# A change to a kernel

A Trainium2 kernel in raw Bass. Each change is traced through the code before it is run; then its result is given, and at the end why.

## The inputs

From the reference program:

~~~python
kernel_name = 'mk_metaformer_d1_conv_nchw256_r2_008c9d'
~~~

The reference program's inputs, by name, type and shape:

~~~text
x: float32 [4, 128, 32, 32]
L0_conv_qkv_cmp_w: float32 [128, 384]
L0_conv_qkv_cmp_b: float32 [384]
L0_conv_qkv_slc_w: float32 [128, 384]
L0_conv_qkv_slc_b: float32 [384]
L0_conv_cmpk_w1: float32 [2048, 256]
L0_conv_cmpk_b1: float32 [256]
L0_conv_cmpk_w2: float32 [256, 128]
L0_conv_cmpk_b2: float32 [128]
L0_conv_cmpv_w1: float32 [2048, 256]
L0_conv_cmpv_b1: float32 [256]
L0_conv_cmpv_w2: float32 [256, 128]
L0_conv_cmpv_b2: float32 [128]
L0_conv_pos_embed: float32 [1, 16, 128]
L0_conv_win_qkv_w: float32 [128, 384]
L0_conv_win_qkv_b: float32 [384]
L0_conv_win_proj_w: float32 [128, 128]
L0_conv_win_proj_b: float32 [128]
L0_conv_win_bias_table: float32 [169, 4]
L0_conv_proj_cmp_w: float32 [128, 128]
L0_conv_proj_cmp_b: float32 [128]
L0_conv_proj_slc_w: float32 [128, 128]
L0_conv_proj_slc_b: float32 [128]
L0_conv_gate_w1: float32 [128, 32]
L0_conv_gate_b1: float32 [32]
L0_conv_gate_w2: float32 [32, 3]
L0_conv_gate_b2: float32 [3]
L0_ffn_Wr: float32 [128, 8]
L0_ffn_br: float32 [8]
L0_ffn_ln_g: float32 [8, 128]
L0_ffn_ln_b: float32 [8, 128]
L0_ffn_W1: float32 [8, 128, 512]
L0_ffn_b1: float32 [8, 512]
L0_ffn_W2: float32 [8, 512, 128]
L0_ffn_b2: float32 [8, 128]
~~~

## The kernel

This version passes the check below. Parts that the changes do not touch are left out, as marked.

~~~python
import concourse.bass as bass
from concourse import mybir
import itertools
from contextlib import ExitStack
F32 = mybir.dt.float32
U32 = mybir.dt.uint32
ALU = mybir.AluOpType
ACT = mybir.ActivationFunctionType
AX = mybir.AxisListType
B, C, H, W = 4, 128, 32, 32
# ... lines 11 to 16 stand in the diff
NPOS = KS * KS
NBH = (H - KS) // 2 + 1
NB = NBH * NBH
M0, M1 = 128, NB - 128
# ... lines 21 to 26 left out
NQ = 4
# ... lines 28 to 40 left out
NRING = 3
PSLOT = 6
O_LAG = 6
# ... lines 44 to 52 left out
NTILE = [2 * len(g) * N // 128 + E - 1 for g in BATCH]
# ... lines 54 to 62 left out
TSTEP = 24
# ... lines 64 to 92 left out
ROW_GB, ROW_BR = ROW_STEP + TSTEP, ROW_STEP + TSTEP + 3
ROW_BASE1 = ROW_BR + E
NROW = ROW_BASE1 + E
def psum_plan():
    plan, uses = {}, [0] * 8
    def put(bank, name):
        plan[name] = (bank, uses[bank])
        uses[bank] += 1
    def around(banks):
        turn = itertools.cycle(banks)
        def fill(*names):
            for name in names:
                put(next(turn), name)
        return fill
    def scores(s, t, b):
        for i in range(HEADS):
            put(i, f"S{s}{t}{i}@{b}")
    def turned(s, t, b):
        for k in range(2):
            put(4 + k, f"T{s}{t}{'ab'[k]}@{b}")
# ... lines 113 to 124 stand in the diff
                scores("c", t + 1, b)
            extra(*compressed_extras(b, t))
            if t >= NT + 1:
                put(0, f"SW{t - NT - 1}@{b}")
        extra = around((4, 5, 6, 7))
        if h < B:
            put(3, f"mk@{h}")
# ... lines 132 to 195 left out
    return ([f"fh{k}"] if 0 <= k - H_LAG < NALL else []) + [f"fx{k}"]
def compressed_extras(b, t):
# ... lines 198 to 207 stand in the diff
        names += [f"{n}@{prev}" for n in before_it.get(t, ())]
        names += [f"{n}@{b}" for n in late_head.get(t, ())]
    return names + [f"{n}@{b}" for n in own.get(t, ())]
# ... lines 211 to 220 left out
def build(nc, x, wqkv_c, wqkv_s, wqkv_w, w1k, w1v, w2k, w2v, gate_w1, gate_w2, projs, wr, fw1, fw2, fb1,
          fgb, fb2, bias_tab, cols_d, rows_d, ident_d, bias_d, before_d, pad_d, xs_d, z_d, t_d, out):
    plan, fills = psum_plan()
    with ExitStack() as ctx:
# ... lines 225 to 231 left out
        w1_sb = sb("w1_sb", [128, E * WPK])
# ... lines 233 to 238 left out
        gw2_sb = sb("gw2_sb", [128, NQ * 3])
# ... lines 240 to 242 left out
        before = sb("before", [128, 128])
# ... lines 244 to 246 left out
        rows = sb("rows", [128, NROW])
# ... lines 248 to 250 left out
        def col(name, p0=0, p1=128):
            return cols[p0:p1, COL[name]:COL[name] + 1]
        x_sb = sb("x_sb", [128, N])
# ... lines 254 to 270 left out
        hk = sb("hk", [128, 2, NB])
        hv = sb("hv", [128, 2, NB])
        r_gh = sb("r_gh", [128, N])
        gh = r_gh
# ... lines 275 to 277 left out
        b1k = sb("b1k", [128, 2])
# ... lines 279 to 287 left out
        PT = R[:, 0:2 * HEADS * PSLOT * 128].rearrange("p (a h n) -> p a h n", a=2, h=HEADS)
# ... lines 289 to 304 left out
        g_cmp, g_win = wx_room[:, 0:N], wx_room[:, N:2 * N]
# ... lines 306 to 339 left out
        mv = sb("mv", [128, NT, 2])
# ... lines 341 to 345 left out
        ge = sb("ge", [128, NT, 3])
# ... lines 347 to 378 left out
        w2_in, win_in, tail_in, ffn_in = sem("w2_in"), sem("win_in"), sem("tail_in"), sem("ffn_in")
# ... lines 380 to 384 left out
        xwin_ready = sem("xwin_ready")
# ... lines 386 to 394 left out
        xt_ready, xn_ready = sem("xt_ready"), sem("xn_ready")
# ... lines 396 to 409 left out
        def bank(name):
            k = plan[name][0]
            return ps[:, 512 * k:512 * k + 512]
        def filled(name):
            k, n = plan[name]
            return bank_full[k], n + 1
        def copied(name):
            k, n = plan[name]
            return bank_read[k], n + 2
        def full_sem(name):
            return bank_full[plan[name][0]]
        def read_sem(name):
            return bank_read[plan[name][0]]
# ... lines 423 to 439 left out
        def _(sp):
            sp.dma_start(x_sb[:, :], x[0, :, :]).then_inc(x_in, 16)
            sp.dma_start(ident[:, :], ident_d).then_inc(const_in, 16)
            sp.dma_start(cols[:, :], cols_d).then_inc(const_in, 16)
            sp.dma_start(rows[:, :], rows_d[0, :].partition_broadcast(128)).then_inc(const_in, 16)
# ... lines 445 to 451 left out
            sp.dma_start(w1k_sb, w1k.rearrange("(c s) n -> c s n", s=NPOS)).then_inc(wk_in, 16)
            sp.dma_start(w1v_sb, w1v.rearrange("(c s) n -> c s n", s=NPOS)).then_inc(wv_in, 16)
# ... lines 454 to 464 left out
            sp.dma_start(x_sb[:, :], x[1, :, :]).then_inc(x_in, 16)
            for b in range(B):
                if b + 2 < B:
                    sp.wait_ge(*filled(f"xt1@{b + 1}"))
                    sp.dma_start(x_sb[:, :], x[b + 2, :, :]).then_inc(x_in, 16)
# ... lines 470 to 472 left out
                for i in range(SEL_SP):
                    idx = sp.value_load(topc[0:1, i:i + 1], min_val=0, max_val=NBLK - 1)
                    sp.dma_start(xg[:, i, :], xblk[:, bass.ds(idx, 1), :].rearrange("p a s -> p (a s)")).then_inc(xg_in, 16)
                if b + 2 == B:
                    sp.wait_ge(*copied(f"mk@{b + 1}"))
                    sp.wait_ge(*copied(f"mv@{b + 1}"))
                    sp.dma_start(fw_sb[:, :, 0:HF], fw1.rearrange("e p n -> p e n")).then_inc(ffn_in, 16)
                    for c in range(HC):
                        sp.dma_start(fw_sb[:, :, W1X + C * c:W1X + C * c + C],
                                     fw2[:, C * c:C * c + C, :].rearrange("e p n -> p e n")).then_inc(ffn_in, 16)
                    sp.dma_start(fw_sb[:, :, O_B1:O_B1 + HC], fb1).then_inc(ffn_in, 16)
# ... lines 484 to 540 left out
        def _(pool):
# ... lines 542 to 545 left out
            gp.memset(gw2_sb[:, :], 0.0).then_inc(zeroed, 1)
# ... lines 547 to 549 left out
            for q in range(NQ):
                pool.dma_start(gw2_sb[GH * q:GH * q + GH, 3 * q:3 * q + 3], gate_w2).then_inc(win_in, 16)
# ... lines 552 to 554 left out
            def second_inverse_root(k, b):
                inverse_root(k)
                pool.wait_ge(rstd_ready, k + 1)
                gp.tensor_tensor(var2[:, 0, :], rstd[:, :], mv[:, :, 1], ALU.mult).then_inc(rstd2_step, 1)
# ... lines 559 to 561 left out
                gp.tensor_scalar(var2[:, 0, :], var2[:, 1, :], EPS_T, None, ALU.add).then_inc(rstd2_step, 1)
                pool.wait_ge(rstd2_step, 4 * b + 3)
                gp.tensor_tensor(rstd2[:, :], var2[:, 0, :], minus_half[:, :], ALU.pow).then_inc(rstd2_step, 1)
            def windows_of_image(h):
                pool.wait_ge(*copied(f"xh0@{h}"))
                pool.wait_ge(*copied(f"xh1@{h}"))
                if h > 0:
                    pool.wait_ge(*filled(f"vw{NVW - 1}@{h - 1}"))
                    pool.wait_ge(*filled(f"qw{len(WPARTS) - 1}@{h - 1}"))
# ... lines 571 to 665 left out
        def _(act):
            sc = nc.scalar
            def copy_out(name, dst, src=None, bias=None, scale=1.0):
# ... lines 669 to 674 left out
                ins.then_inc(read_sem(name), 1)
            def image_by_tokens(h, i):
                copy_out(f"xt{i}@{h}", x_tok[h % 2][:, 4 * i:4 * i + 4, :].rearrange("p t c -> p (t c)"))
# ... lines 678 to 685 left out
            def router_input(b, i):
                copy_out(f"tt{i}@{b}", xtT[:, 512 * i:512 * i + 512])
            def window_queries(b, i):
                dst, n = wparts(qwT, i)
                copy_out(f"qw{i}@{b}", dst, bank(f"qw{i}@{b}")[:, 0:n], bias=col("bq_w"))
            def window_values(b, g):
# ... lines 692 to 698 left out
                last.then_inc(read_sem(name), 1)
            def window_keys(h, i):
                name = f"kw{i}@{h}"
                act.wait_ge(*filled(name))
                for k, (mask, bias) in enumerate((("even", "bk_we"), ("odd", "bk_wo"))):
                    dst, n = wparts(kbdw[:, k, :], i)
                    last = sc.activation(dst, bank(name)[:, 0:n], ACT.Identity, bias=col(bias), scale=col(mask))
# ... lines 706 to 716 stand in the diff
                    last = sc.activation(hk[:, a, :], hk[:, a, :], ACT.Gelu, bias=b1k[:, a:a + 1])
                last.then_inc(hk_ready, 1)
            def gate_hidden(h):
                name = f"gh@{h}"
# ... lines 721 to 727 stand in the diff
                    if h % 2 == 0:
                        act.wait_ge(max_ready, 2 * (b * 2 * NT + (NT if s == "s" else 0) + t) + h // 2 + 1)
                    name = f"S{s}{t}{h}@{b}"
                    total = Z[:, t % NRING, h:h + 1] if s == "c" else Zs[:, t, h:h + 1]
                    sc.activation(Pb[t % NRING][:, h, 0:m], bank(name)[:, 0:m], ACT.Exp,
                                  bias=nmx[:, t % NRING, h:h + 1], accum_out=total).then_inc(read_sem(name), 1)
            def second_chunk(b, s, t, m1):
                name = f"T{s}{t}b@{b}"
                act.wait_ge(*filled(name))
                dst = PT[0:m1, 1, :, 128 * (t % PSLOT):128 * (t % PSLOT) + 128]
                src = bank(name)[0:m1, :].rearrange("p (h n) -> p h n", h=HEADS)
                if s == "c":
                    sc.activation(dst, src, ACT.Copy, accum_out=impacc[0:m1, 1, t:t + 1]).then_inc(read_sem(name), 1)
                else:
                    sc.activation(dst, src, ACT.Copy).then_inc(read_sem(name), 1)
            def second_pay(b):
                act.wait_ge(xn_ready, b + 1)
                sc.activation(pay[:, 1, :, 0:C], pay[:, 0, :, 0:C], ACT.Copy).then_inc(pay2_ready, 1)
            def second_weight(b):
                act.wait_ge(ldif_ready, b + 1)
                sc.activation(ldif[:, 1, :], ldif[:, 0, :], ACT.Exp).then_inc(lexp_ready, 1)
            def opening():
# ... lines 750 to 757 left out
                    queries(f"qc{i}@0", qT, i, 0)
# ... lines 759 to 768 stand in the diff
            def gates_by_rows(b):
                name = f"gb@{b}"
# ... lines 771 to 773 left out
            def compressed_tiles(b):
                h, prev = b + 1, b - 1
                for t in range(NT + F_LAG):
                    if t < NT:
                        exps(b, "c", t, NB)
                    if 0 <= t - C_LAG < NT:
                        second_chunk(b, "c", t - C_LAG, M1)
# ... lines 781 to 788 stand in the diff
                        for i in range(2):
                            router_input(prev, i)
                    if t == 3:
                        if h < B:
                            for i in range(2):
                                image_by_tokens(h, i)
                        if prev >= 0:
                            second_pay(prev)
# ... lines 797 to 806 stand in the diff
                            for i in range(2):
# ... lines 808 to 822 stand in the diff
                    if t == 10:
                        window_values(b, 2)
                        window_values(b, 3)
                        gates_by_channels(b, "gw", g_win)
            def window_stage(b):
                h = b + 1
                for g in range(NGRP + OW_LAG):
# ... lines 830 to 836 left out
                    if 0 <= g - PW_LAG < NGRP:
                        for p in pairs_of(g - PW_LAG):
# ... lines 839 to 841 left out
                            sc.activation(ptw[0:WTOK, p % 4, :, 0:np_],
                                          bank(name)[0:WTOK, :].rearrange("p (h n) -> p h n", h=HEADS)[:, :, 0:np_],
                                          ACT.Copy).then_inc(read_sem(name), 1)
            def selected_tiles(b):
                h = b + 1
                for t in range(NT + F_LAG):
# ... lines 848 to 853 left out
                    if t == O_LAG:
# ... lines 855 to 861 stand in the diff
                    if t == NT + 1 and h < B:
# ... lines 863 to 881 left out
            def expert_step(k):
# ... lines 883 to 890 left out
                for c in range(HC):
                    last = sc.activation(hT(n)[:, 128 * c:128 * c + 128], bank(f"fh{k}")[:, C * c:C * c + C], ACT.Gelu,
                                         bias=wx(n)[:, O_B1 + c:O_B1 + c + 1])
                last.then_inc(read_sem(f"fh{k}"), 1)
# ... lines 895 to 923 left out
        def _(dve):
# ... lines 925 to 943 left out
            def row_variances(eps):
# ... lines 945 to 948 left out
                ve.tensor_scalar(vpe[:, :], mv[:, :, 1], eps, None, ALU.add).then_inc(var_ready, 1)
# ... lines 950 to 956 left out
            def window_keys(h, i):
                name = f"kw{i}@{h}"
                dve.wait_ge(*filled(name))
                for k, mask in enumerate(("even", "odd")):
# ... lines 961 to 973 stand in the diff
            def gates(h):
                dve.wait_ge(gate_exp_ready, h + 1)
                link(ve.tensor_scalar(ge[:, :, :], ge[:, :, :], 1.0, None, ALU.add))
                ve.reciprocal(gtok[:, :, :], ge[:, :, :]).then_inc(gates_ready, 1)
                dve.wait_ge(gates_ready, h + 1)
# ... lines 979 to 986 left out
            def branch_output(b, s, i):
                name, scale = f"O{s}{i}@{b}", f"{'gc' if s == 'c' else 'zs'}{i}@{b}"
                dst, by = (ocT, g_cmp) if s == "c" else (osT, z_slc)
                dve.wait_ge(*copied(scale))
                dve.wait_ge(*filled(name))
                ve.tensor_tensor(dst[:, 512 * i:512 * i + 512], bank(name), by[:, 512 * i:512 * i + 512], ALU.mult)\
                  .then_inc(read_sem(name), 1)
# ... lines 994 to 1007 left out
            def first_chunk(b, s, t):
                name = f"T{s}{t}a@{b}"
                dve.wait_ge(*filled(name))
                dst = PT[:, 0, :, 128 * (t % PSLOT):128 * (t % PSLOT) + 128]
                src = bank(name).rearrange("p (h n) -> p h n", h=HEADS)
                if s == "c":
                    ve.tensor_scalar(dst, src, 1.0, None, ALU.mult, ALU.add,
                                     accum_out=impacc[:, 0, t:t + 1]).then_inc(read_sem(name), 1)
                else:
                    ve.tensor_copy(dst, src).then_inc(read_sem(name), 1)
            def window_scores(b, g):
# ... lines 1019 to 1022 left out
                ve.scalar_tensor_tensor(
# ... lines 1024 to 1026 left out
                    op0=ALU.mult, op1=ALU.add).then_inc(read_sem(f"SW{g}@{b}"), 1)
# ... lines 1028 to 1038 left out
            def window_outputs(b, q):
# ... lines 1040 to 1049 left out
                last.then_inc(read_sem(name), 1)
            def top_blocks(b):
                name = f"imp@{b}"
                dve.wait_ge(*filled(name))
                ve.tensor_copy(imprun[0:1, 0, :], bank(name)[0:1, 0:NB]).then_inc(read_sem(name), 1)
# ... lines 1055 to 1086 left out
            def selected_values(b):
                flip(b, 1, "bv_s")
                ve.scalar_tensor_tensor(
                    out=vselT[:, :].rearrange("p (k i) -> p k i", i=NPOS), in0=kflip[:, :, 1, :],
                    scalar=col("m1"), in1=khalf[:, :, :], op0=ALU.mult, op1=ALU.add).then_inc(vselT_ready, 1)
            def image_half(b, j):
# ... lines 1093 to 1096 left out
                ve.tensor_tensor(t_tok[:, q, :].rearrange("p t c -> p (t c)"), bank(name),
                                 x_tok[b % 2][:, q, :].rearrange("p t c -> p (t c)"), ALU.add)\
                  .then_inc(read_sem(name), 1)
                dve.wait_ge(*copied(name))
                row_sums(t_tok, range(HT * j, HT * j + HT), t_ready if j and b + 1 < B else None)
            def router_logits(b):
                name = f"rt@{b}"
                dve.wait_ge(*filled(name))
                ve.tensor_tensor(lg[:, :, :], bank(name)[:, 0:NT * E].rearrange("p (t e) -> p t e", e=E),
                                 rows[:, ROW_BR:ROW_BR + E].unsqueeze(1).to_broadcast([128, NT, E]), ALU.add)\
                  .then_inc(read_sem(name), 1)
# ... lines 1108 to 1126 left out
            def router_counts(b):
# ... lines 1128 to 1136 left out
                ve.tensor_scalar(dest[:, :], dest[:, :], float(N), None, ALU.add).then_inc(dest_ready, 1)
            def ranks(b):
# ... lines 1139 to 1148 left out
                last.then_inc(read_sem(name), 1)
# ... lines 1150 to 1156 left out
            def payload(b):
                dve.wait_ge(xt_ready, b * 2 + 2)
# ... lines 1159 to 1164 left out
            def opening():
                for i in range(2):
                    dve.wait_ge(*copied(f"xt{i}@0"))
# ... lines 1168 to 1170 left out
                for i in range(2):
                    name = f"vc{i}@0"
                    dve.wait_ge(*filled(name))
                    ve.tensor_scalar(vcT[:, 16 * i:16 * i + 16, :].rearrange("p r c -> p (r c)"), bank(name),
                                     col("bv_c"), None, ALU.add).then_inc(read_sem(name), 1)
                window_keys(0, 0)
                window_keys(0, 2)
                dve.wait_ge(*filled("pb"))
                ve.tensor_copy(pos_rows, bank("pb")[:, 0:2 * C]).then_inc(read_sem("pb"), 1)
# ... lines 1180 to 1187 stand in the diff
                    if t < NT:
                        maxima(b, "c", t, NB)
                    if 1 <= t <= NT:
                        divide(b, t - 1)
                    if 0 <= t - C_LAG < NT:
# ... lines 1193 to 1205 stand in the diff
                            dve.wait_ge(*copied(f"xt{i}@{h}"))
                        row_sums(x_tok[h % 2])
# ... lines 1208 to 1211 left out
                    if t == 5 and h < B:
                        if prev >= 0:
                            dve.wait_ge(*filled(f"tt1@{prev}"))
# ... lines 1215 to 1220 stand in the diff
                        branch_output(b, "c", 0)
                    if t == 7 and prev >= 0:
# ... lines 1223 to 1229 left out
            def window_stage(b):
# ... lines 1231 to 1233 left out
                ve.tensor_reduce(impcol[0:M1, 1:2], impacc[0:M1, 1, :], AX.X, ALU.add).then_inc(impcol_ready, 1)
# ... lines 1235 to 1279 left out
            def step(ins):
# ... lines 1281 to 1294 left out
            def table_columns(q):
# ... lines 1296 to 1304 left out
                ve.tensor_tensor(tab[0:m, 1:2], tabf[0:m, 1:2], first, ALU.add).then_inc(tab_columns, 1)
            def table_rows(q):
                m, at_ = NTILE[q], NTILE[0] * q
# ... lines 1308 to 1312 left out
            def expert_step(k):
# ... lines 1314 to 1326 left out
                last.then_inc(read_sem(name), 1)
# ... lines 1328 to 1333 left out
            def result(b, halves):
                k = b % 2
                total = zz[k][0]
                for j in halves:
# ... lines 1338 to 1341 left out
                    ve.tensor_tensor(total[:, q], total[:, q], zz[k][1][:, q], ALU.add).then_inc(sum_half, 1)
                    dve.wait_ge(sum_half, 2 * b + j + 1)
                    ve.tensor_tensor(total[:, q], total[:, q], t_all[b][:, q], ALU.add).then_inc(sum_ready, 1)
# ... lines 1345 to 1392 left out
        def _(pe):
            mm, tr = nc.tensor.matmul, nc.tensor.transpose
            claimed = [0] * 8
            def claim(name):
                k, n = plan[name]
                assert n == claimed[k], (name, n, claimed[k])
                claimed[k] += 1
                pe.wait_ge(bank_read[k], n + 1)
            def transposes(name, srcs, k, m):
                claim(name)
                for j, src in enumerate(srcs):
                    last = tr(bank(name)[0:m, k * j:k * j + k], src, ident[0:k, 0:k])
                last.then_inc(full_sem(name), 1)
            def project(name, weights, rhs, n):
                claim(name)
# ... lines 1408 to 1417 stand in the diff
                    transposes(f"xh{i}@{h}", [xhat_tok[:, 4 * i + j, :] for j in range(4)], 128, 128)
            def block_projection(h, name, k):
# ... lines 1420 to 1422 left out
            def slc_queries(h):
                for i in range(2):
                    project(f"qs{i}@{h}", qkvs_sb[:, 0:C], pixels(i), 512)
            def gate_hidden(h):
# ... lines 1427 to 1431 left out
                last.then_inc(full_sem(name), 1)
            def window_projection(b, name, k, i):
                w0, nw = WPARTS[i]
                project(f"{name}{i}@{b}", qkvw_sb[:, C * k:C * k + C], xwin[:, w0:w0 + nw, 0:WTOK], nw * WTOK)
            def window_values(b, g):
# ... lines 1437 to 1442 left out
                last.then_inc(full_sem(name), 1)
            def key_layer(h, steps_):
                for step in steps_:
                    a, s = divmod(step, NPOS)
                    if step == 0:
                        for i in range(2):
                            pe.wait_ge(*copied(f"kc{i}@{h}"))
                        claim(f"mk@{h}")
                    r, c = divmod(s, KS)
                    last = mm(bank(f"mk@{h}")[:, NB * a:NB * a + NB], w1k_sb[:, s, C * a:C * a + C],
                              kcT[:, r:r + 2 * NBH - 1:2, c:c + 2 * NBH - 1:2],
                              start=(s == 0), stop=(s == NPOS - 1))
                    if step == 2 * NPOS - 1:
                        last.then_inc(full_sem(f"mk@{h}"), 1)
# ... lines 1457 to 1472 stand in the diff
                else:
                    pe.wait_ge(*copied(f"mk@{h}"))
                name = f"k2@{h}"
                claim(name)
# ... lines 1477 to 1492 stand in the diff
                        last = mm(bank(name)[0:m, C * i:C * i + C], hv[:, a, M0 * i:M0 * i + m], w2v_sb[:, a, :],
                                  start=(a == 0), stop=(a == 1))
                last.then_inc(full_sem(name), 1)
            def scores(b, s, t, m):
                q = qT if s == "c" else qTs
                for h in range(HEADS):
                    claim(f"S{s}{t}{h}@{b}")
                pe.nop(nofuse=True)
                for h in range(HEADS):
                    name, p0 = f"S{s}{t}{h}@{b}", HD * h
                    mm(bank(name)[:, 0:m], q[p0:p0 + HD, 128 * t:128 * t + 128], kbd[p0:p0 + HD, 0:m],
                       start=True, stop=True).then_inc(full_sem(name), 1)
            def first_scores(h):
                pe.wait_ge(*copied(f"qc1@{h}"))
                pe.wait_ge(*copied(f"k2@{h}"))
# ... lines 1508 to 1516 left out
            def branch_output(b, s, i, chunks):
# ... lines 1518 to 1529 left out
                last.then_inc(full_sem(name), 1)
            def window_scores(b, g):
# ... lines 1532 to 1535 left out
                for i, p in enumerate(pairs_of(g)):
                    for j, w in enumerate(windows_of(p)):
                        for k in range(2):
# ... lines 1539 to 1542 left out
                            if i == len(pairs_of(g)) - 1 and j == len(windows_of(p)) - 1:
                                last.then_inc(wscore_half if k else full_sem(f"SW{g}@{b}"), 1)
            def window_turns(b, q):
                pe.wait_ge(wprob_ready, b * NGRP + q + 1)
                for i, p in enumerate(pairs_of(q)):
# ... lines 1548 to 1555 left out
                    last.then_inc(full_sem(name), 1)
            def window_outputs(b, q):
# ... lines 1558 to 1567 left out
                last.then_inc(full_sem(name), 1)
            def gates_by_channels(b, which, i):
                pe.wait_ge(gates_ready, b + 1)
                for j in range(2):
                    transposes(f"{which}{j}@{b}", [gtok[:, HT * j + t, i:i + 1].to_broadcast([128, 128]) for t in range(HT)], 128, 128)
# ... lines 1573 to 1577 left out
            def two_branches_by_tokens(b, j):
                if j == 0:
                    pe.wait_ge(*copied(f"gb@{b}"))
# ... lines 1581 to 1585 left out
                for t in range(HT):
                    for i, src in ((0, ocT), (2, owT)):
                        mm(bank(f"pj{j}@{b}")[:, C * t:C * t + C], src[:, 128 * (HT * j + t):128 * (HT * j + t) + 128],
                           proj_sb[:, i, :], start=False, stop=False)
            def third_branch_by_tokens(b, j):
                pe.wait_ge(*copied(f"Os{j}@{b}"))
                for t in range(HT):
# ... lines 1593 to 1602 stand in the diff
                name = f"rt@{b}"
                claim(name)
                pe.nop(nofuse=True)
                for t in range(NT):
                    last = mm(bank(name)[:, E * t:E * t + E], xtT[:, 128 * t:128 * t + 128], wr_sb[:, :],
                              start=True, stop=True)
                last.then_inc(full_sem(name), 1)
            def ranks(b):
                pe.wait_ge(picks_ready, b + 1)
                name = f"rk@{b}"
                claim(name)
                mm(bank(name)[:, 0:NT * E], before[:, :], picks[:, :, :], start=True, stop=False)
                last = mm(bank(name)[:, 0:NT * E], ones[:, :], cum[:, 0:NT, :], start=False, stop=True)
                if last_of_batch(b):
# ... lines 1617 to 1623 stand in the diff
                block_projection(0, "vc", 2)
                block_projection(0, "qc", 0)
                pe.wait_ge(win_in, 16 * (1 + NQ))
                gate_hidden(0)
                pe.wait_ge(xwin_ready, 1)
                for i in range(len(WPARTS)):
                    window_projection(0, "kw", 1, i)
                pe.wait_ge(wk_in, 16)
                claim("pb")
                for i in range(NPOS // 4):
                    for j in range(4):
                        s = 4 * i + j
                        last = mm(bank("pb")[32 * j:32 * j + 32, 0:2 * C], cols[:, COL_POS + s:COL_POS + s + 32],
                                  w1k_sb[:, s, :], start=(i == 0), stop=(i == NPOS // 4 - 1))
                last.then_inc(full_sem("pb"), 1)
                key_layer(0, range(2 * NPOS))
                pe.wait_ge(*copied("pb"))
                claim("pc")
                for a in range(2):
                    last = mm(bank("pc")[:, a:a + 1], pos_rows[:, C * a:C * a + C], col("quads"),
# ... lines 1644 to 1653 stand in the diff
                h, prev = b + 1, b - 1
                for t in range(NT + F_LAG):
                    if 0 <= t - T_LAG < NT:
                        turned_probabilities(b, "c", t - T_LAG, (M0, M1))
# ... lines 1658 to 1698 stand in the diff
                        if prev >= 0:
                            ranks(prev)
                    if t == 10:
                        window_values(b, 2)
                        window_values(b, 3)
                        gates_by_channels(b, "gw", 2)
                    if t + 1 < NT:
                        scores(b, "c", t + 1, NB)
                    if t >= NT + 1:
                        if t == NT + 1:
                            for i in range(len(WPARTS)):
                                pe.wait_ge(*copied(f"qw{i}@{b}"))
                                pe.wait_ge(*copied(f"kw{i}@{b}"))
                            pe.nop(nofuse=True)
                        window_scores(b, t - NT - 1)
            def window_stage(b):
# ... lines 1715 to 1721 left out
                mm(bank(name)[0:1, M0:NB], impcol[0:M1, 1:2], ident[0:M1, 0:M1], start=True, stop=True)\
                    .then_inc(full_sem(name), 1)
                branch_output(b, "c", 1, (M0, M1))
                for g in range(W_EARLY, NGRP + OW_LAG):
# ... lines 1726 to 1741 left out
                    if g == SEL_STEP:
# ... lines 1743 to 1750 left out
                        last.then_inc(full_sem(name), 1)
            def selected_tiles(b):
                h = b + 1
                for t in range(NT + F_LAG):
# ... lines 1755 to 1761 stand in the diff
                        pe.wait_ge(vselT_ready, b + 1)
                        transposes(f"vt@{b}", [vselT[:, 128 * a:128 * a + 128] for a in range(2)], 128, 128)
                    if t == O_LAG + 1:
# ... lines 1765 to 1789 left out
            def table_rows(q):
# ... lines 1791 to 1796 left out
                last.then_inc(full_sem(f"tb{q}"), 1)
            def expert_step(k):
                n = k - H_LAG
                if 0 <= n < NALL:
# ... lines 1801 to 1807 left out
                    last.then_inc(full_sem(f"fh{k}"), 1)
# ... lines 1809 to 1826 left out
                last.then_inc(full_sem(name), 1)
# ... lines 1828 to 1831 left out
            def last_seam_and_experts(b):
                two_branches_by_tokens(b, 1)
                branch_output(b, "s", 1, (128, 128))
                expert_step(STEP_OS)
# ... lines 1836 to 1842 stand in the diff
                        ranks(b)
# ... lines 1844 to 1860 left out
def kernel(**inputs):
# ... lines 1862 to 1866 left out
    def put(name, v):
        v = v.reshape(-1)
        cols[:v.size, COL[name]] = v
# ... lines 1870 to 1873 left out
    for s, k in (("c", "cmp"), ("s", "slc"), ("w", "win")):
        bias = p[f"qkv_{k}_b" if s != "w" else "win_qkv_b"]
# ... lines 1876 to 1891 left out
    put("gate_b1", np.tile(p["gate_b1"], NQ))
# ... lines 1893 to 1902 left out
    rows = np.zeros((1, NROW), np.float32)
# ... lines 1904 to 1910 left out
    biases = np.zeros((HT, 3, HT, C), np.float32)
# ... lines 1912 to 1940 left out
~~~

## The check

Each version is built for the chip and then run in the instruction-level simulator with its race detector on. The run must end, and the outputs must be finite and agree with the reference within bounds. A version can fail by a data race, a semaphore race, a deadlock, NaN or inf, wrong values, a read of memory that it has not written, or a refusal by the build. The simulator fills memory that was never written with NaN and refuses most reads of bytes that still belong to an earlier tile. The race detector takes semaphore waits and drains, with what follows from them, as order. Queue order serves between TensorE's matmuls and transposes, except in the row-tile case below; on another engine it does not order a compute instruction's write after an earlier compute instruction's read, whatever the distance. It also counts as data races, when nothing orders them, two engines on one PSUM bank and 32-partition quadrant, reads included; two matmuls from different row tiles of one tiling mode into one bank and quadrant; and two Pool instructions in which different Q7 cores both read or both write the same 16 partitions, the cores being counted from each operand's start partition. A wait on an engine's compute instruction covers its earlier compute instructions. Most reads of SBUF or PSUM bytes last written under another tensor's name are refused, padding included.

## Change 1, to the kernel above

~~~diff
--- before.py
+++ after.py
@@ -11,6 +11,7 @@
 N = H * W
 NT = N // 128
 HT = NT // 2
+MW_SLOTS = 4
 HEADS, HD = 4, 32
 SCALE = HD ** -0.5
 KS = 4
@@ -113,12 +114,16 @@
     late = around((6, 0, 1, 2, 3, 7, 4, 5))
     every = around(range(8))
     every(*(f"{n}@0" for n in ("xt0", "xt1", "xh0", "xh1", "kc0", "kc1", "vc0", "vc1", "qc0", "qc1", "gh",
-                               "kw0", "kw1", "kw2")), "pb", "mk@0", "pc", "mv@0", "k2@0", "gv@0")
+                               "kw0", "kw1", "kw2")), "pb", "mk@0", "pc", "mv@0", "k2@0")
     scores("c", 0, 0)
     for b in range(B):
         h = b + 1
-        extra = around((6, 7))
+        put(6, f"mw@{b}")
         for t in range(NT + F_LAG):
+            if t == 0:
+                extra = around((7,))
+            if t == MW_SLOTS:
+                extra = around((7, 6))
             if 0 <= t - T_LAG < NT:
                 turned("c", t - T_LAG, b)
             if t + 1 < NT:
@@ -198,10 +203,10 @@
     h, prev = b + 1, b - 1
     following = {3: ("xt0", "xt1"), 6: ("xh0", "xh1"), 8: ("kc0", "kc1"), 9: ("vc0", "vc1")}
     before_it = {2: ("tt0", "tt1"), 3: ("rt",), 9: ("rk",)}
-    late_head = {0: ("gv", "kw0"), 1: ("kw1",), 4: ("kw2",)}
-    own = {1: ("vw0",), 4: ("gc0", "gc1"), 5: ("qs0", "qs1", "qw0"), 6: ("qw1",), 7: ("vw1", "qw2"),
-           8: ("gb",), 10: ("vw2", "vw3", "gw0", "gw1")}
-    names = [f"Oc0@{b}"] if t == O_LAG + 1 else []
+    late_head = {0: ("kw0",), 1: ("kw1",), 4: ("kw2",)}
+    own = {1: ("vw0",), 4: ("qs0", "qs1"), 5: ("gv", "qw0"), 6: ("gc0", "gc1"), 7: ("vw1", "qw1"),
+           8: ("gb", "qw2"), 10: ("vw2", "vw3", "gw0", "gw1")}
+    names = [f"Oc0@{b}"] if t == O_LAG + 1 else [f"gg@{b}"] if t == 0 else []
     if h < B:
         names += [f"{n}@{h}" for n in following.get(t, ())]
     if prev >= 0:
@@ -706,11 +711,16 @@
                 last.then_inc(read_sem(name), 1)
             def key_blocks(h):
                 copy_out(f"k2@{h}", kbd[:, 0:NB], bank(f"k2@{h}")[:, 0:NB], bias=col("b2k"))
-            def hidden_from_bank(name, dst, biases):
+            def hidden_keys_from_bank(h):
+                name = f"mk@{h}"
                 act.wait_ge(*filled(name))
                 for a in range(2):
-                    last = sc.activation(dst[:, a, :], bank(name)[:, NB * a:NB * a + NB], ACT.Gelu, bias=biases[a])
+                    last = sc.activation(hk[:, a, :], bank(name)[:, NB * a:NB * a + NB], ACT.Gelu, bias=b1k[:, a:a + 1])
                 last.then_inc(read_sem(name), 1)
+            def hidden_values(h, a):
+                name = f"{('mv', 'mw')[a]}@{h}"
+                act.wait_ge(*filled(name))
+                sc.activation(hv[:, a, :], bank(name)[:, 0:NB], ACT.Gelu, bias=col(f"b1v{a}")).then_inc(read_sem(name), 1)
             def hidden_keys_in_place(h):
                 act.wait_ge(*copied(f"mk@{h}"))
                 for a in range(2):
@@ -721,7 +731,7 @@
                 act.wait_ge(*filled(name))
                 sc.activation(gh[:, 0:QTOK], bank(name)[:, 0:QTOK], ACT.Gelu, bias=col("gate_b1")).then_inc(read_sem(name), 1)
             def gate_exp(h):
-                act.wait_ge(*copied(f"gv@{h}"))
+                act.wait_ge(*copied(f"gg@{h}"))
                 sc.activation(ge[:, :, :], ge[:, :, :], ACT.Exp, scale=-1.0).then_inc(gate_exp_ready, 1)
             def exps(b, s, t, m):
                 for h in range(HEADS):
@@ -759,10 +769,9 @@
                 gate_hidden(0)
                 window_keys(0, 1)
                 act.wait_ge(*copied("pc"))
-                hidden_from_bank("mk@0", hk, [b1k[:, a:a + 1] for a in range(2)])
-                hidden_from_bank("mv@0", hv, [col(f"b1v{a}") for a in range(2)])
+                hidden_keys_from_bank(0)
+                hidden_values(0, 0)
                 key_blocks(0)
-                gate_exp(0)
             def gates_by_channels(b, which, dst):
                 for i in range(2):
                     copy_out(f"{which}{i}@{b}", dst[:, 512 * i:512 * i + 512])
@@ -781,8 +790,8 @@
                     if t == 0 and prev >= 0:
                         window_keys(b, 0)
                     if t == 1:
+                        gate_exp(b)
                         if prev >= 0:
-                            gate_exp(b)
                             window_keys(b, 1)
                         window_values(b, 0)
                     if t == 2 and prev >= 0:
@@ -797,10 +806,10 @@
                     if t == 4:
                         if prev >= 0:
                             window_keys(b, 2)
-                        gates_by_channels(b, "gc", g_cmp)
-                    if t == 5:
+                        hidden_values(b, 1)
                         for i in range(2):
                             queries(f"qs{i}@{b}", qTs, i, 1)
+                    if t == 5:
                         window_queries(b, 0)
                     if t == 6:
                         if h < B:
@@ -808,15 +817,16 @@
                                 pixels(h, i)
                         if prev >= 0:
                             second_weight(prev)
-                        window_queries(b, 1)
+                        gates_by_channels(b, "gc", g_cmp)
                     if t == 7:
                         window_values(b, 1)
-                        window_queries(b, 2)
+                        window_queries(b, 1)
                     if t == 8:
                         if h < B:
                             for i in range(2):
                                 block_keys(h, i)
                         gates_by_rows(b)
+                        window_queries(b, 2)
                     if t == 9 and h < B:
                         for i in range(2):
                             block_values(h, i)
@@ -855,7 +865,7 @@
                         selected_scales(b, 0)
                     if t == NT and h < B:
                         hidden_keys_in_place(h)
-                        hidden_from_bank(f"mv@{h}", hv, [col(f"b1v{a}") for a in range(2)])
+                        hidden_values(h, 0)
                         gate_hidden(h)
                     if t == NT + 1:
                         selected_scales(b, 1)
@@ -961,13 +971,17 @@
                     dst, n = wparts(kbdw[:, k, :], i)
                     last = ve.tensor_scalar(dst, bank(name)[:, 0:n], col("bk_w"), col(mask), ALU.add, ALU.mult)
                 last.then_inc(read_sem(name), 1)
-            def compressed_values_and_gates(h):
+            def gate_logits(h):
+                name = f"gg@{h}"
+                dve.wait_ge(*filled(name))
+                for j in range(NT // NQ):
+                    at_ = 3 * NQ * j
+                    last = ve.tensor_tensor(ge[:, j:NT:NT // NQ, :], bank(name)[:, at_:at_ + 3 * NQ].rearrange("p (q g) -> p q g", g=3),
+                                            rows[:, ROW_GB:ROW_GB + 3].unsqueeze(1).to_broadcast([128, NQ, 3]), ALU.add)
+                last.then_inc(read_sem(name), 1)
+            def compressed_values(h):
                 name = f"gv@{h}"
                 dve.wait_ge(*filled(name))
-                for j in range(NT // NQ):
-                    at_ = 2 * C + 3 * NQ * j
-                    ve.tensor_tensor(ge[:, j:NT:NT // NQ, :], bank(name)[:, at_:at_ + 3 * NQ].rearrange("p (q g) -> p q g", g=3),
-                                     rows[:, ROW_GB:ROW_GB + 3].unsqueeze(1).to_broadcast([128, NQ, 3]), ALU.add)
                 ve.tensor_tensor(v_sb[:, 0, :], bank(name)[:, 0:C], rows[:, ROW_B2V:ROW_B2V + C], ALU.add)
                 ve.tensor_tensor(v_sb[0:M1, 1, :], bank(name)[0:M1, C:2 * C], rows[0:M1, ROW_B2V:ROW_B2V + C],
                                  ALU.add).then_inc(read_sem(name), 1)
@@ -1180,8 +1194,6 @@
                 dve.wait_ge(*filled("pc"))
                 ve.tensor_tensor(b1k[:, :], bank("pc")[:, 0:2], cols[:, COL["b1k0"]:COL["b1k0"] + 2], ALU.add)\
                   .then_inc(read_sem("pc"), 1)
-                compressed_values_and_gates(0)
-                gates(0)
             def compressed_tiles(b):
                 h, prev = b + 1, b - 1
                 for t in range(NT + F_LAG):
@@ -1193,13 +1205,14 @@
                         first_chunk(b, "c", t - C_LAG)
                     if t == 0 and prev >= 0:
                         row_variances(EPS_T)
-                        compressed_values_and_gates(b)
                     if t == 1 and prev >= 0:
                         dve.wait_ge(*filled(f"xh1@{b}"))
                         normalised(2 * prev + 2, t_tok, xt_tok, xt_ready)
                     if t == 2 and prev >= 0:
                         payload(prev)
-                    if t == 3 and prev >= 0:
+                    if t == 0:
+                        gate_logits(b)
+                    if t == 3:
                         gates(b)
                     if t == 3 and h < B:
                         for i in range(2):
@@ -1215,6 +1228,8 @@
                         normalised(2 * b + 1, x_tok[h % 2], xhat_tok, xhat_tok_ready)
                     if t == 5 and prev >= 0:
                         router_maxima(prev)
+                    if t == 5:
+                        compressed_values(b)
                     if t == 6 and prev >= 0:
                         router_choices(prev)
                     if t == O_LAG + 1:
@@ -1408,10 +1423,9 @@
                 mm(bank(name)[:, 0:n], weights, rhs, start=True, stop=True).then_inc(full_sem(name), 1)
             def pixels(i):
                 return xhatT[:, 16 * i:16 * i + 16, :]
-            def image_by_tokens(h):
+            def image_by_tokens(h, i):
                 pe.wait_ge(x_in, h * 16 + 16)
-                for i in range(2):
-                    transposes(f"xt{i}@{h}", [x_sb[:, 512 * i + 128 * j:512 * i + 128 * j + 128] for j in range(4)], 128, 128)
+                transposes(f"xt{i}@{h}", [x_sb[:, 512 * i + 128 * j:512 * i + 128 * j + 128] for j in range(4)], 128, 128)
             def normalised_image(h):
                 for i in range(2):
                     pe.wait_ge(xhat_tok_ready, h * 2 + i + 1)
@@ -1457,16 +1471,21 @@
             def value_layer(h, steps_):
                 for step in steps_:
                     a, s = divmod(step, NPOS)
+                    name = f"{('mv', 'mw')[a]}@{h}"
                     if step == 0:
                         for i in range(2):
                             pe.wait_ge(*copied(f"vc{i}@{h}"))
-                        claim(f"mv@{h}")
+                    if s == 0:
+                        claim(name)
                     r, c = divmod(s, KS)
-                    last = mm(bank(f"mv@{h}")[:, NB * a:NB * a + NB],
+                    last = mm(bank(name)[:, 0:NB],
                               w1v_sb[:, s, C * a:C * a + C], vcT[:, r:r + 2 * NBH - 1:2, c:c + 2 * NBH - 1:2],
                               start=(s == 0), stop=(s == NPOS - 1))
-                    if step == 2 * NPOS - 1:
-                        last.then_inc(full_sem(f"mv@{h}"), 1)
+                    if s == NPOS - 1:
+                        last.then_inc(full_sem(name), 1)
+            def value_part(h, t, j):
+                at_ = NPOS + NPOS // MW_SLOTS * t + NPOS // MW_SLOTS // 2 * j
+                value_layer(h, range(at_, at_ + NPOS // MW_SLOTS // 2))
             def compressed_keys(h):
                 if h > 0:
                     pe.wait_ge(hk_ready, h)
@@ -1477,16 +1496,21 @@
                 for a in range(2):
                     last = mm(bank(name)[:, 0:NB], w2k_sb[:, a, :], hk[:, a, :], start=(a == 0), stop=(a == 1))
                 last.then_inc(full_sem(name), 1)
-            def compressed_values_and_gates(h):
-                name = f"gv@{h}"
+            def gate_logits(h):
+                name = f"gg@{h}"
                 pe.wait_ge(*copied(f"gh@{h}"))
                 claim(name)
                 pe.nop(nofuse=True)
                 for j in range(NT // NQ):
-                    at_ = 2 * C + 3 * NQ * j
-                    mm(bank(name)[:, at_:at_ + 3 * NQ], gh[:, 128 * j:128 * j + 128], gw2_sb[:, :],
-                       start=True, stop=True)
+                    at_ = 3 * NQ * j
+                    last = mm(bank(name)[:, at_:at_ + 3 * NQ], gh[:, 128 * j:128 * j + 128], gw2_sb[:, :],
+                              start=True, stop=True)
+                last.then_inc(full_sem(name), 1)
+            def compressed_values(h):
+                name = f"gv@{h}"
                 pe.wait_ge(*copied(f"mv@{h}"))
+                pe.wait_ge(*copied(f"mw@{h}"))
+                claim(name)
                 pe.nop(nofuse=True)
                 for i, m in enumerate((M0, M1)):
                     for a in range(2):
@@ -1593,10 +1617,9 @@
                     last = mm(bank(f"pj{j}@{b}")[:, C * t:C * t + C], osT[:, 128 * (HT * j + t):128 * (HT * j + t) + 128],
                               proj_sb[:, 1, :], start=False, stop=(t == HT - 1))
                 last.then_inc(full_sem(f"pj{j}@{b}"), 1)
-            def router_input(b):
-                for i in range(2):
-                    pe.wait_ge(xt_ready, b * 2 + i + 1)
-                    transposes(f"tt{i}@{b}", [xt_tok[:, 4 * i + j, :] for j in range(4)], 128, 128)
+            def router_input(b, i):
+                pe.wait_ge(xt_ready, b * 2 + i + 1)
+                transposes(f"tt{i}@{b}", [xt_tok[:, 4 * i + j, :] for j in range(4)], 128, 128)
             def router_logits(b):
                 for i in range(2):
                     pe.wait_ge(*copied(f"tt{i}@{b}"))
@@ -1617,7 +1640,8 @@
                     last = mm(bank(name)[:, NT * E:NT * E + E], ones[:, :], cum[:, NT, :], start=True, stop=True)
                 last.then_inc(full_sem(name), 1)
             def opening():
-                image_by_tokens(0)
+                for i in range(2):
+                    image_by_tokens(0, i)
                 normalised_image(0)
                 pe.wait_ge(proj_in, 32)
                 block_projection(0, "kc", 1)
@@ -1644,10 +1668,9 @@
                               start=True, stop=True)
                 last.then_inc(full_sem("pc"), 1)
                 pe.wait_ge(wv_in, 16)
-                value_layer(0, range(2 * NPOS))
+                value_layer(0, range(NPOS))
                 pe.wait_ge(w2_in, 32)
                 compressed_keys(0)
-                compressed_values_and_gates(0)
                 pe.wait_ge(tail_in, 80)
                 first_scores(0)
             def compressed_tiles(b):
@@ -1658,41 +1681,52 @@
                     if t == O_LAG + 1:
                         pe.wait_ge(*copied(f"gv@{b}"))
                         branch_output(b, "c", 0, (M0, M1))
-                    if t == 0 and prev >= 0:
-                        compressed_values_and_gates(b)
-                        pe.wait_ge(xwin_ready, b + 1)
-                        window_projection(b, "kw", 1, 0)
+                    if t == 0:
+                        gate_logits(b)
+                        value_part(b, t, 0)
+                        if prev >= 0:
+                            pe.wait_ge(xwin_ready, b + 1)
+                            window_projection(b, "kw", 1, 0)
+                        value_part(b, t, 1)
                     if t == 1:
                         if prev >= 0:
                             window_projection(b, "kw", 1, 1)
+                        value_part(b, t, 0)
+                        value_part(b, t, 1)
                         window_values(b, 0)
-                    if t == 2 and prev >= 0:
-                        router_input(prev)
+                    if t == 2:
+                        for i in range(2):
+                            if prev >= 0:
+                                router_input(prev, i)
+                            value_part(b, t, i)
                     if t == 3:
-                        if h < B:
-                            image_by_tokens(h)
+                        for i in range(2):
+                            if h < B:
+                                image_by_tokens(h, i)
+                            value_part(b, t, i)
                         if prev >= 0:
                             router_logits(prev)
                     if t == 4:
                         if prev >= 0:
                             window_projection(b, "kw", 1, 2)
-                        gates_by_channels(b, "gc", 0)
+                        slc_queries(b)
                     if t == 5:
-                        slc_queries(b)
+                        compressed_values(b)
                         window_projection(b, "qw", 0, 0)
                     if t == 6:
                         if h < B:
                             for i in range(2):
                                 pe.wait_ge(*copied(f"qs{i}@{b}"))
                             normalised_image(h)
-                        window_projection(b, "qw", 0, 1)
+                        gates_by_channels(b, "gc", 0)
                     if t == 7:
                         window_values(b, 1)
-                        window_projection(b, "qw", 0, 2)
+                        window_projection(b, "qw", 0, 1)
                     if t == 8:
                         if h < B:
                             block_projection(h, "kc", 1)
                         gates_by_rows(b)
+                        window_projection(b, "qw", 0, 2)
                     if t == 9:
                         if h < B:
                             block_projection(h, "vc", 2)
@@ -1755,7 +1789,7 @@
                     if 0 <= t - T_LAG < NT:
                         turned_probabilities(b, "s", t - T_LAG, (128, 128))
                     if t < NT and h < B:
-                        value_layer(h, range(4 * t, 4 * t + 4))
+                        value_layer(h, range(2 * t, 2 * t + 2))
                     if t + 1 < NT:
                         scores(b, "s", t + 1, 256)
                     if t == T_LAG - 1:
@@ -1836,7 +1870,8 @@
                 third_branch_by_tokens(b, 1)
                 for k in range(STEP_OS + 1, NSTEP):
                     if k == STEP_TT:
-                        router_input(b)
+                        for i in range(2):
+                            router_input(b, i)
                     if k == STEP_RT:
                         router_logits(b)
                     if k == STEP_RK:
~~~

### Trace

1. Hunks in the diff's order.
- `MW_SLOTS = 4` is new.
- `psum_plan`: `gv@0` leaves the opening. `mw@b` goes to bank 6. Extras use bank 7 alone for t = 0..3, then 7, 6.
- `compressed_extras`: `gg` at 0, `gv` at 5, and `qs`, `gc`, `qw` moved.
- ACT: `hidden_values(h, a)` writes half of `hv` per call. `gate_exp` waits on `gg`. The calls are moved to match.
- DVE: `gate_logits` writes `ge` from `gg`, and `compressed_values` writes `v_sb` at t == 5.
- PE: `value_layer` is split into `mv` (steps 0..15) and `mw` (steps 16..31). `value_part` spreads `mw` over slots 0..3 of the next compressed stage. `image_by_tokens` and `router_input` take one half each. The selected stage does `range(2 * t, 2 * t + 2)`.
- No hunk touches SP.

2. Does `mw` cover all sixteen steps? `at_ = 16 + 4t + 2j`, two steps each. t=0, j=0 gives 16, 17. t=2, j=0 gives 24, 25. t=3, j=1 gives 30, 31. Step 16 has s=0, so it claims and uses `start`. Step 31 has s=15, so it stops and increments `full_sem`. For `mv`, with NT = 8, slots 0..7 give steps 0..15. Both groups are complete.

3. Can another matmul's `start` clear the partial sum in bank 6 during slots 0..3? The Trainium skill's PSUM page says that `first_mm` clears the bits of its own bank and the quadrants it writes. In those slots scores use banks 0..3, turned probabilities 4 and 5, extras 7. Bank 6 is held by `mw` alone, and the next user `qs` claims it after the read count, so the sum stands.

4. Does PE claim in plan order, for b >= 1?
- t=0: the plan puts mw on 6, then gg and kw0 on 7. PE runs gate_logits, part 0 (claims mw), kw0.
- t=1: kw1, vw0 on 7. PE runs kw1, parts, vw0.
- t=2: tt0, tt1 on 7. PE matches.
- t=3: xt0, xt1, rt. PE matches.
- t=4: kw2 on 7, qs0 on 6, qs1 on 7. PE runs kw2, then `slc_queries`.
- t=5: gv on 6, qw0 on 7. t=6: xh0, xh1, gc0, gc1. t=7: Oc0, vw1, qw1. t=8: kc0, kc1, gb, qw2. PE agrees in each.
For b=0, t=4 gives qs0 on 7 and qs1 on 6, which also agrees. The `claim` assertion is satisfied on these lines.

5. Does one bank for the extras close a cycle? At t=2 tt1 waits for the read of tt0, done by ACT at its t=2 after `exps` of tile 2. Those scores were issued by PE at the end of its t=1. At t=3 xt1 waits on the ACT copy of xt0, and rt on that of xt1, both in ACT's slot 3. kw0 waits on DVE's `gate_logits` in slot 0. ACT's `hidden_values(b, 1)` in slot 4 needs PE slot 3. PE slot 5 needs that ACT read. PE slot 7 needs `copied(gv)` from DVE slot 5. Every wait points to an equal or earlier slot, in an order each queue can reach. No cycle shows.

6. `ge` and `gtok`: DVE writes `ge` at t=0, and ACT waits `copied(gg@b)` at t=1. DVE waits `gate_exp_ready` at t=3, and PE waits `gates_ready` before gc at t=6. Image 0 now takes the same route, and its opening calls are gone on both sides. The counts b+1 still match.

7. `hv`: ACT writes half 0 at the end of the selected stage, after `filled(mv@h)`. The last PE readers of the old `hv` are the gv matmuls at slot 5 of the previous compressed stage, earlier in the PE queue. A wait on a later matmul covers them. Half 1 is written after `filled(mw@b)`. PE then waits for both copies before reading. `v_sb` is written after `filled(gv@b)`, which also follows the earlier branch outputs. These close.

8. `vcT`: its reads now last until slot 3 of the next compressed stage. Where h < B, the next writers copy vc at slot 9, after `filled`, and those projections sit behind the mw matmuls on PE. No overlap there.

9. `w1v_sb` also lives longer. Who overwrites it? SP, when b + 2 == B, that is b = 2, executes
`sp.wait_ge(*copied(f"mk@{b + 1}"))`, `sp.wait_ge(*copied(f"mv@{b + 1}"))`, then `sp.dma_start(fw_sb[:, :, 0:HF], fw1...)`, the fw2 blocks and fb1.
The buffer is declared `w1_sb = sb("w1_sb", [128, E * WPK])`, sized as E packs of expert weights. The lines that make `fw_sb`, `w1k_sb` and `w1v_sb` out of it are left out. The size in expert packs, and a weight load held until the mk and mv layers of the last image are done, fit only a shared room.

10. Did that wait cover all reads before the change? `mv@3` was then filled at step 31, the last read of `w1v_sb`. Its copy therefore stood after every matmul on those weights.

11. Does it now? `mv@3` is filled at step 15, in slot 7 of `selected_tiles(2)`. ACT reads it at t == NT through `hidden_values(h, 0)`. SP is then free to start the FFN loads. PE reads `w1v_sb[:, s, C * a:C * a + C]` with a = 1 in steps 16..31 of `value_part(3, t, j)`, slots 0..3 of `compressed_tiles(3)`. These come after the rest of the selected stage for image 2. SP has no wait on `mw@3`, and PE's printed waits there do not name `ffn_in`.

12. Could another wait in between order them? SP's gather waits for image 2 come before, not after, so they cannot cover matmuls of image 3. The DMA writes and the sixteen matmul reads are unordered. The DMA would normally even land first, leaving expert weights where `w1v` should be, and image 3's compressed values would be wrong. The race detector meets the unordered pair whichever way the timing falls.

13. Weighing: bank order, accumulation, slot cycles, `hv`, `ge`, `v_sb` and `vcT` close. The unchanged SP wait on `mv@3` no longer covers the second half of the value layer. The one unseen link is the aliasing of `w1v_sb` with `fw_sb`, strongly implied by the wait itself. The forecast is a data race between the FFN weight load and the mw@3 matmuls. Wrong values would be its consequence, ranked after it.

Verdict before the run: it fails with a data race (chance of passing: 6 in 100).

### Result

The version failed with a data race.

~~~text
RaceCondition: Single-core race (core 0)
READ(w1_sb) without proper synchronization with prior op WRITE(w1_sb) that updates ffn_in to 16, but this READ only waited on ffn_in >= 0. The prior op is SDMA packets on HWDGE queue of SP (qSPDynamicHW) engines 0,1,2,3,4,5,6,7,8,9,10,11,12,13,14,15 (#50 on engine 0).
Prior Instruction I-479 :  SP DMACopy wait:S[bank_read6]>=58 out=[dt.float32@w1_sb_set:[[8240, 128], [1030, 8], [1, 512]]] in=[dt.float32@fw1_set:[[512, 128], [65536, 8], [1, 512]]] queue=qSPDynamicHW mode=Copy oob_is_err=True cce_op=AluOpType.bypass single_packet=False ant_dge_precooked=True  update:S[ffn_in]+=16
Current Instruction I-13276 :  PE Matmult wait:S[bank_read6]>=59 out=[dt.float32@ps_set+3072:[[4096, 128], [1, 225]]] in=[dt.float32@r_vc_set:[[1024, 128], [64, 15], [2, 15]], dt.float32@w1_sb_set+4224:[[8240, 128], [1, 128]]] start_tensor_calc=True stop_tensor_calc=False tile_size=(128, 128) tile_position=(0, 0) 
~~~

## Trying a fix

Steps 9 to 11 found this. I-479 is the first `fw1` load, held only by `mv@3` (`bank_read6>=58`). I-13276 is step 16, first matmul of `mw@3` (claim at 59), reading `w1_sb` at 4224 = 4096 + 128. SP must wait for the read of `mw@3`.

~~~diff
--- before.py
+++ after.py
@@ -481,5 +481,5 @@
                 if b + 2 == B:
                     sp.wait_ge(*copied(f"mk@{b + 1}"))
-                    sp.wait_ge(*copied(f"mv@{b + 1}"))
+                    sp.wait_ge(*copied(f"mw@{b + 1}"))
                     sp.dma_start(fw_sb[:, :, 0:HF], fw1.rearrange("e p n -> p e n")).then_inc(ffn_in, 16)
                     for c in range(HC):
~~~

The wait becomes `bank_read6>=60`. ACT counts that read after `filled(mw@3)`, which follows step 31 and every earlier PE read of `w1_sb`; all FFN loads stand behind it. SP is now held until ACT's slot 4 of `compressed_tiles(3)`. A left-out SP line needed before then could deadlock, or a left-out buffer reuse in the tail could show next. Images 1 and 2 passed these slots without a report, though without this hold of SP; both risks look small. Chance of passing: 87 in 100.

The patched version passed the check.

The run confirms that moving the SP wait to `mw@3` closes the race, and no deadlock or second fault showed; the patched version was not run on a chip. The patch cures the fault. It gives up the overlap of the FFN loads with slots 0 to 3 of `compressed_tiles(3)`. "held only by `mv@3`" is too strong: the `mk` wait stands before it. The base 4096 rests on left-out lines.

## Why change 1 failed

A load into a shared room must be ordered after the last read of what lies there. The message shows the `fw1` load and the first matmul of `mw@3` unordered on `w1_sb`, and the Trainium skill's overview calls unsynced concurrent access to one memory a real hazard. Before the change the fill of `mv@3` stood behind all those reads, so its copy protected them. A chip could be harmed: expert weights could replace `w1v` before PE reads them (not run).

The trace in hindsight. The forecast was right. Steps 10 and 11 decided it and hold: the old `mv@3` fill stood behind all the reads, and "SP has no wait on `mw@3`". Step 9 inferred the sharing of `w1_sb` from the wait, because the lines that carve it up are left out; the message settles it by naming `w1_sb` for both the write and the read. Step 12's "would normally even land first" was a guess about timing; it fits the message, where the DMA's write is the prior op. The bank order, slot cycle, `hv` and `vcT` closures of steps 3 to 8 fit the patched version, which passed with only the SP wait changed.

To carry over. When one layer under one name is split into two named groups and the second is moved later, find every wait on the old name, including those on DMA queues that reuse the operand's room, and ask whether the first group still covers the last read of each operand.
